# A change to a kernel

A Trainium2 kernel in raw Bass. Each change is traced through the code before it is run; then its result is given, and at the end why.

## The inputs

From the reference program:

~~~python
kernel_name = 'mk_adaln_d1_jaxref_r8_db7c1e'
~~~

The reference program's inputs, by name, type and shape:

~~~text
L0_attn_x: float32 [16, 256, 128]
L0_attn_Wqkv: float32 [128, 384]
L0_attn_bqkv: float32 [384]
L0_attn_Wln: float32 [128, 128]
L0_attn_bln: float32 [128]
L0_ffn_Wqkv: float32 [6, 128, 3072]
L0_ffn_q_scale: float32 [6, 64]
L0_ffn_k_scale: float32 [6, 64]
L0_ffn_Wo: float32 [6, 1024, 128]
L0_ffn_ln_g: float32 [6, 128]
L0_ffn_ln_b: float32 [6, 128]
L0_ffn_W1: float32 [6, 128, 682]
L0_ffn_b1: float32 [6, 682]
L0_ffn_W2: float32 [6, 341, 128]
L0_ffn_b2: float32 [6, 128]
L0_c: float32 [16, 128]
L0_wmod: float32 [128, 768]
~~~

## The kernel

This version passes the check below. Parts that the changes do not touch are left out, as marked.

~~~python
from contextlib import ExitStack
import numpy as np
import concourse.bass as bass
from concourse import mybir
F32 = mybir.dt.float32
BF16 = mybir.dt.bfloat16
ALU = mybir.AluOpType
ACT = mybir.ActivationFunctionType
AX_X = mybir.AxisListType.X
P = 128
BATCH, TOKENS, DIM = 16, 256, 128
DEPTH, HEADS, DIM_HEAD, WINDOW = 6, 16, 64, 32
INNER = HEADS * DIM_HEAD
DIM_INNER = int(DIM * 4 * 2 / 3)
QK_SCALE = 8.0
PAIRS = HEADS // 2
TILES = TOKENS // P
# ... lines 18 to 31 left out
LN_EXP_SET = "natural_log_exp_and_others"
SQRT_SET = "sqrt_and_others"
# ... lines 34 to 58 left out
def build(nc, t):
    with ExitStack() as ctx:
        def sb(name, shape, dt=F32):
            return ctx.enter_context(nc.sbuf_tensor(name, shape, dt))
        def sem(name):
            return ctx.enter_context(nc.semaphore(name))
        score_ps = [ctx.enter_context(nc.psum_tensor(f"score_ps{e}", [P, 512], F32)) for e in range(2)]
        ring_ps = [ctx.enter_context(nc.psum_tensor(f"ring_ps{i}", [P, 512], F32)) for i in range(2)]
        out_ps = [ctx.enter_context(nc.psum_tensor(f"out_ps{e}", [P, 512], F32)) for e in range(2)]
        turn_ps = ctx.enter_context(nc.psum_tensor("turn_ps", [P, 512], F32))
        small_ps = ctx.enter_context(nc.psum_tensor("small_ps", [P, 512], F32))
        norm2_ps = small_ps[:, 0:4 * HEADS].rearrange("p (t n) -> p t n", t=TILES)
        ident = sb("ident", [P, P])
# ... lines 72 to 76 left out
        mean_ones = sb("mean_ones", [P, P])
        center = sb("center", [P, P])
        ones_col = sb("ones_col", [P, 1])
        ones_row = sb("ones_row", [1, P])
        biases = sb("biases", [P, 2])
        ln_eps, zero_col = (biases[:, i:i + 1] for i in range(2))
# ... lines 83 to 92 left out
        x_all = sb("x_all", [P, BATCH * TOKENS])
        x1_all = sb("x1_all", [P, BATCH * TOKENS])
# ... lines 95 to 104 left out
        qt = [sb(f"qt{i}", [P, PAIRS, TOKENS]) for i in range(2)]
# ... lines 106 to 116 left out
        x1 = sb("x1", [P, TOKENS])
        xs1 = sb("xs1", [P, TOKENS])
        xc = sb("xc", [P, TOKENS])
        xc_sq = sb("xc_sq", [P, TOKENS])
        log_var = sb("log_var", [P, TOKENS])
        rstd = sb("rstd", [P, TOKENS])
        xn = sb("xn", [P, TOKENS])
# ... lines 124 to 130 left out
        mod = sb("mod", [P, BATCH, 6])
        mod_b = sb("mod_b", [P, 6])
        carved = [0]
        def carve(parts, *shape):
            size = int(np.prod(shape))
            room = WINDOWS * PAIRS * DIM_HEAD
            if carved[0] < room < carved[0] + size:
                carved[0] = room
            at_ = carved[0] % room
            view = v2[carved[0] // room][0:parts, :, :].rearrange("p w n -> p (w n)")[:, at_:at_ + size]
            carved[0] += size
            if len(shape) == 2:
                return view.rearrange("p (a b) -> p a b", b=shape[1])
            if len(shape) == 3:
                return view.rearrange("p (a b c) -> p a b c", b=shape[1], c=shape[2])
            return view
        w0 = carve(P, 3 * DIM)
        w_ln = carve(P, DIM)
        bias0 = carve(1, 3 * DIM)
# ... lines 150 to 156 stand in the diff
        qk_sum = carve(P, TILES, 2)
        qk_inv = carve(P, TILES, 2)
        qk_n = carve(P, TILES, 2, DIM)
        qk_nsq = carve(P, TILES, 2, DIM)
        q_n2 = carve(P, TILES)
        k_n2 = carve(P, 1)
        q_norm = carve(P, TILES)
        k_norm = carve(P, 1)
        q_r = carve(P, TILES)
        k_r = carve(P, 1)
        q_fin = carve(P, TILES, DIM)
        q_fin_t = carve(P, TOKENS)
        v_tok = carve(P, TILES, DIM)
# ... lines 170 to 175 stand in the diff
        mask = carve(P, TILES, KEYS)
        head_sel = carve(3 * HEADS, PAIRS, P)
        consts_landed = sem("consts_landed")
        x_landed = sem("x_landed")
        wqkv_landed = sem("wqkv_landed")
        wv_landed = sem("wv_landed")
        scales_landed = sem("scales_landed")
        late_landed = sem("late_landed")
        out_landed = sem("out_landed")
        consts_ready = sem("consts_ready")
        memset_done = sem("memset_done")
# ... lines 187 to 198 stand in the diff
            sem(n) for n in ("wrot_k_ready", "rk_parts", "b1_turned", "b1_ready", "v_made"))
        clamped, norms_ready, r_ready, rkt_ready, kn_ready, v_even_ready, v_odd_ready = (
            sem(n) for n in ("clamped", "norms_ready", "r_ready", "rkt_ready", "kn_ready", "v_even_ready",
                             "v_odd_ready"))
        s_ready, max_ready, nb_ready, exp_ready, inv_ready, turned, turned_copied, pv_ready, att_ready = (
            sem(n) for n in ("s_ready", "max_ready", "nb_ready", "exp_ready", "inv_ready", "turned", "turned_copied",
                             "pv_ready", "att_ready"))
        (wo_ready, x1_ready, xs1_ready, cen_ready, xcsq_ready, var_ready, log_ready, rstd_ready,
         xg_ready, w1_ready, gelu_ready, hidden_ready, w2_ready, x_ready) = (
            sem(n) for n in ("wo_ready", "x1_ready", "xs1_ready", "cen_ready", "xcsq_ready", "var_ready",
                             "log_ready", "rstd_ready", "xg_ready", "w1_ready", "gelu_ready",
                             "hidden_ready", "w2_ready", "x_ready"))
        e_fin, e_turned, e_out, e_mod = (sem(n) for n in ("e_fin", "e_turned", "e_out", "e_mod"))
        def at(g, per_batch, n=0):
            return g * per_batch + (CREDIT + n)
        def start_with_credit(eng, *sems):
            for s in sems:
                eng.sem_inc(s, CREDIT)
# ... lines 217 to 226 left out
        def walk(eng, step):
# ... lines 228 to 237 left out
            with eng.Fori(0, DEPTH - 1) as layer:
                g0 = layer * BATCH
                middle(g0)
                batch(step, g0 + (BATCH - 1), BATCH - 1, 1, b_ahead=0, new_layer=layer + 1)
                batch(step, g0 + BATCH, 0, 0, b_behind=BATCH - 1)
                step(("B1",), g0 + BATCH, 0, 0, layer + 1)
            g0 = (DEPTH - 1) * BATCH
            middle(g0)
            batch(step, g0 + (BATCH - 1), BATCH - 1, 1, ahead=False)
# ... lines 247 to 252 stand in the diff
            return w[:, col:col + INNER].rearrange("p (h a c) -> p h a c", a=2, c=HALF)
        def turn_index(s):
            return [x for x in SCHEDULE if x[0] in ("T", "OT")].index(s)
        def bank_of(s):
            if s in RING:
                return ring_ps[RING.index(s) % 2]
            return out_ps[A_KIND[s[1]][1] % 2]
        def alone(eng):
            eng.sem_inc(gates_passed, 1)
# ... lines 262 to 264 left out
        def _(sp):
            loads = [(ident[:, :], t["ident"]), (mask[:, :, :], t["mask"]), (head_ones[:, :], t["head_ones"]),
                     (head_sel[:, :, :], t["head_sel"]), (rotary[:, :, :], t["rotary"]),
                     (cond[:, :], t["L0_c"]), (wmod[:, :], t["L0_wmod"]), (w0[:, :], t["L0_attn_Wqkv"]),
                     (w_ln[:, :], t["L0_attn_Wln"]),
                     (bias0[:, :], t["L0_attn_bqkv"].rearrange("(a n) -> a n", a=1)),
                     (v_bias[:, :], t["L0_attn_bqkv"][2 * DIM:3 * DIM].rearrange("(p a) -> p a", a=1)),
                     (out_bias[:, :], t["L0_attn_bln"].rearrange("(p a) -> p a", a=1)),
                     (biases[:, :], t["biases"]),
                     (ones_row[:, :], t["ones_row"])]
            assert len(loads) == n_consts
            for dst, src in loads:
# ... lines 277 to 283 stand in the diff
                return t[name][bass.ds(layer, 1)]
            def column(name, layer, lo, hi):
                return row(name, layer)[:, lo:hi].rearrange("a (p o) -> (a p) o", o=1)
            with sp.Fori(0, DEPTH) as layer:
                sp.wait_ge(proj_ready, at(layer * BATCH, A_STEPS))
                sp.dma_start(wqkv[:, 0:2 * INNER], row("L0_ffn_Wqkv", layer)[:, :, 0:2 * INNER]
                             .rearrange("a p n -> (a p) n")).then_inc(wqkv_landed, 16)
                sp.wait_ge(tables_ready, at(layer, 1))
                for e in range(2):
                    for n, name in enumerate(("L0_ffn_q_scale", "L0_ffn_k_scale")):
# ... lines 294 to 300 left out
                sp.wait_ge(v_made, at(layer * BATCH, WINDOWS))
                sp.dma_start(wqkv[:, 2 * INNER:3 * INNER], row("L0_ffn_Wqkv", layer)[:, :, 2 * INNER:3 * INNER]
                             .rearrange("a p n -> (a p) n")).then_inc(wv_landed, 16)
                sp.wait_ge(x_ready, at(layer * BATCH + BATCH, 1))
                sp.dma_start(wo[:, :, :], row("L0_ffn_Wo", layer).rearrange("a (j p) n -> (a p) j n", p=P)
                             ).then_inc(late_landed, 16)
                sp.dma_start(w1[:, :], row("L0_ffn_W1", layer).rearrange("a p n -> (a p) n")).then_inc(late_landed, 16)
# ... lines 308 to 314 left out
                for n, name in enumerate(("L0_ffn_ln_g", "L0_ffn_ln_b", "L0_ffn_b2")):
                    sp.dma_start(ln_vecs[:, n:n + 1], column(name, layer, 0, DIM)).then_inc(late_landed, 16)
            out_dram = t["out"].rearrange("b (t p) c -> b p t c", p=P)
            with sp.Fori(0, BATCH) as b:
                sp.wait_ge(e_out, at(b, 1, 1))
                sp.dma_start(out_dram[bass.ds(b, 1), :, :, :].rearrange("a p t c -> (a p) t c"), x_out[:, :, :]
                             ).then_inc(out_landed, 16)
            sp.wait_ge(out_landed, 16 * BATCH + CREDIT)
        late_per_layer = 2 + 3 * FCHUNKS + 3
# ... lines 324 to 330 stand in the diff
            pool.memset(ones_col[:, :], 1.0)
# ... lines 332 to 337 stand in the diff
                    pool.wait_ge(proj_ready, at(g, A_STEPS))
                    alone(pool)
                    pool.tensor_copy(rk_bf[:, :, 0, :], rk[:, :, :]).then_inc(rk_parts, 1)
                    pool.wait_ge(rk_parts, at(g, 4, 1))
                    pool.tensor_tensor(rk_rest[:, :, :], rk[:, :, :], rk_bf[:, :, 0, :], ALU.subtract
                                       ).then_inc(rk_parts, 1)
                    pool.wait_ge(rk_parts, at(g, 4, 2))
                    alone(pool)
                    pool.tensor_copy(rk_bf[:, :, 1, :], rk_rest[:, :, :]).then_inc(rk_parts, 1)
                    pool.wait_ge(rk_parts, at(g, 4, 3))
                    pool.tensor_tensor(rk_bf[:, :, 2, :], rk_rest[:, :, :], rk_bf[:, :, 1, :], ALU.subtract
                                       ).then_inc(rk_parts, 1)
                if s[0] != "A":
                    return
                if s[1] == 0 and layer is not None:
# ... lines 353 to 359 left out
                    last.then_inc(tables_ready, 1)
                    for a in range(2):
                        last = pool.tensor_copy(w_halves(wrot, 0)[:, :, a, :], w_halves(wqkv, 0)[:, :, 1 - a, :])
                    last.then_inc(wrot_ready, 1)
                kind, n = A_KIND[s[1]]
                if kind == "qk":
                    pool.wait_ge(prod_ready, at(g, QK_STEPS, n + 1))
                    if n == 0:
                        pool.wait_ge(kn_ready, at(g, KN_STEPS))
                    dst = k_raw[:, n, :] if n < PAIRS else qt[parity][:, n - PAIRS, :]
                    pool.tensor_tensor(dst, prod[n % 2][:, 0, :], prod[n % 2][:, 1, :], ALU.add
                                       ).then_inc(rot_ready, 1)
            walk(pool, step)
# ... lines 373 to 428 stand in the diff
                if kind == "A":
                    what, n = A_KIND[s[1]]
                    if what == "qk":
                        act.wait_ge(prod_ready, at(g, QK_STEPS, n + 1))
                        act.wait_ge(norm2_ready, at(g, QK_STEPS, max(n - 1, 0)))
                        nc.scalar.activation(square[n % 2][:, :], bank_of(s)[:, 0:TOKENS], ACT.Square,
                                             bias=zero_col[:, :]).then_inc(sq_ready, 1)
                if kind == "V" and s[1] % 2 == 0:
                    act.wait_ge(v_made, at(g, WINDOWS, V_ORDER.index(s[1]) + 1))
                    nc.scalar.activation(v2[parity][:, s[1], :], bank_of(s)[:, :], ACT.Copy
                                         ).then_inc(v_even_ready, 1)
                if kind == "NS":
# ... lines 441 to 443 left out
                    nc.scalar.activation(norms_[:, :, HEADS * half:HEADS * (half + 1)],
                                         norm2[:, :, HEADS * half:HEADS * (half + 1)], ACT.Sqrt,
                                         bias=zero_col[:, :], scale=QK_SCALE ** -2 if half else 1.0
# ... lines 447 to 449 left out
                if kind == "E":
# ... lines 451 to 455 left out
                    for j in range(2 * part, 2 * part + 2):
                        for e in range(2):
                            h = 2 * j + e
                            last = nc.scalar.activation(
                                probs[i][:, j, e, :], score_ps[e][:, KEYS * j:KEYS * (j + 1)], ACT.Exp,
                                bias=neg_max[:, h:h + 1], scale=rq[parity][:, i, h:h + 1],
                                accum_out=sums[i][:, h:h + 1])
# ... lines 463 to 470 left out
                if kind == "VAR":
                    act.wait_ge(var_ready, at(g, 1, 1))
                    nc.scalar.activation(log_var[:, :], out_ps[0][:, TOKENS:2 * TOKENS], ACT.Ln, bias=ln_eps[:, :]
                                         ).then_inc(log_ready, 1)
                    act.wait_ge(log_ready, at(g, 1, 1))
                    act.wait_ge(xg_ready, at(g, 1))
                    nc.scalar.activation(rstd[:, :], log_var[:, :], ACT.Exp, bias=zero_col[:, :], scale=-0.5
                                         ).then_inc(rstd_ready, 1)
                if kind == "W1":
                    c = s[1]
                    size = FSIZE[c]
                    act.wait_ge(w1_ready, at(g, FCHUNKS, c + 1))
                    act.wait_ge(hidden_ready, at(g, FCHUNKS))
                    nc.scalar.activation(gate[0:size, c, :], out_ps[c % 2][0:size, TOKENS:2 * TOKENS], ACT.Gelu,
                                         bias=b1_full[0:size, 1, c:c + 1]).then_inc(gelu_ready, 1)
                    if c == FCHUNKS - 1:
                        nc.scalar.preload_act_table_set(LN_EXP_SET)
            walk(act, step)
            with act.Fori(0, BATCH) as b:
                act.wait_ge(e_turned, at(b, 1, 1))
                act.wait_ge(out_landed, b * 16 + CREDIT)
                nc.scalar.activation(x_out[:, :, :], turn_ps[:, 0:TOKENS].rearrange("p (t c) -> p t c", t=TILES),
                                     ACT.Copy).then_inc(e_out, 1)
        @block.vector
# ... lines 495 to 502 stand in the diff
            V.tensor_copy(ident_bf[:, :], ident[:, :])
            V.tensor_tensor(center[:, :], ident[:, :], mean_ones[:, :], ALU.subtract)
            V.tensor_copy(head_sel_bf[:, :, :], head_sel[:, :, :])
            for i in range(TILES):
# ... lines 507 to 510 left out
            V.tensor_scalar(cond_e[:, :], cond_e[:, :], 1.0, None, ALU.add).then_inc(c_dve, 1)
# ... lines 512 to 514 left out
            V.tensor_tensor(cond[:, :], cond[:, :], cond_e[:, :], ALU.mult).then_inc(c_dve, 1)
            dve.wait_ge(c_turned, 1)
            V.tensor_copy(cond_t[:, :], small_ps[:, 0:BATCH]).then_inc(c_copied, 1)
            dve.wait_ge(c_mod, 1)
            V.tensor_copy(mod[:, :, :].rearrange("p b m -> p m b"),
                          small_ps[:, 128:128 + 6 * BATCH].rearrange("p (m b) -> p m b", m=6)).then_inc(c_dve, 1)
            dve.wait_ge(c_dve, 4)
            n = 4
            for m in (2, 5):
                g_ = mod[:, :, m]
                V.tensor_scalar(mod_a[:, :, 0], g_, 0.0, 2.0, ALU.is_ge, ALU.mult)
                V.tensor_scalar(mod_a[:, :, 1], g_, -1.0, None, ALU.mult).then_inc(c_dve, 1)
                dve.wait_ge(c_dve, n + 1)
                V.tensor_scalar(mod_a[:, :, 2], mod_a[:, :, 0], -1.0, None, ALU.add)
                V.tensor_tensor(mod_a[:, :, 3], g_, mod_a[:, :, 1], ALU.max).then_inc(c_dve, 1)
                dve.wait_ge(c_dve, n + 2)
                V.tensor_scalar(mod_a[:, :, 4], mod_a[:, :, 3], 0.25, None, ALU.max).then_inc(c_dve, 1)
                dve.wait_ge(c_dve, n + 3)
                V.tensor_tensor(g_, mod_a[:, :, 4], mod_a[:, :, 2], ALU.mult).then_inc(c_dve, 1)
                dve.wait_ge(c_dve, n + 4)
                n += 4
# ... lines 536 to 600 stand in the diff
                    if layer is not None:
                        dve.wait_ge(wqkv_landed, layer * 16 + 16)
                        alone(dve)
                        for a in range(2):
                            last = V.tensor_copy(w_halves(wrot, INNER)[:, :, a, :],
                                                 w_halves(wqkv, INNER)[:, :, 1 - a, :])
                        last.then_inc(wrot_k_ready, 1)
                    dve.wait_ge(x_ready, at(g, 1, 1))
# ... lines 609 to 614 left out
                if kind == "A":
                    what, n = A_KIND[s[1]]
                    if s[1] == 0 and layer is not None:
                        dve.wait_ge(tables_ready, at(layer, 1, 1))
                    if what == "qk":
                        dve.wait_ge(proj_ready, at(g, A_STEPS, s[1] + 1))
                        dve.wait_ge(rot_ready, at(g, QK_STEPS, max(n - 1, 0)))
# ... lines 622 to 664 left out
                if kind in ("T", "OT"):
# ... lines 666 to 668 left out
                    src = turn_ps[:, :].rearrange("p (j c) -> p j c", c=P)
# ... lines 670 to 711 left out
                if kind == "W1":
                    c = s[1]
                    size = FSIZE[c]
                    dve.wait_ge(gelu_ready, at(g, FCHUNKS, c + 1))
                    dve.wait_ge(w2_ready, at(g, 1))
                    V.scalar_tensor_tensor(out=hidden[0:size, c, :], in0=out_ps[c % 2][0:size, 0:TOKENS],
                                           scalar=b1_full[0:size, 0, c:c + 1], in1=gate[0:size, c, :], op0=ALU.add,
                                           op1=ALU.mult).then_inc(hidden_ready, 1)
                if kind == "W2":
                    dve.wait_ge(w2_ready, at(g, 1, 1))
                    V.scalar_tensor_tensor(out=x_all[:, columns(b)], in0=turn_ps[:, 0:TOKENS], scalar=ln_vecs[:, 2:3],
                                           in1=x1[:, :], op0=ALU.add, op1=ALU.add).then_inc(x_ready, 1)
            walk(dve, step)
            dve.wait_ge(x_ready, at(BATCH * (DEPTH + 1), 1))
            with dve.Fori(0, BATCH) as b:
                dve.wait_ge(e_fin, at(b, 1))
                dve.wait_ge(e_turned, at(b, 1))
                alone(dve)
                V.tensor_copy(mod_b[:, :], mod[:, bass.ds(b, 1), :].rearrange("p a m -> p (a m)")).then_inc(e_mod, 1)
                dve.wait_ge(e_mod, at(b, 1, 1))
                V.scalar_tensor_tensor(out=x_fin[:, :], in0=x_all[:, columns(b)], scalar=mod_b[:, 5:6],
                                       in1=x1_all[:, columns(b)], op0=ALU.mult, op1=ALU.add).then_inc(e_fin, 1)
# ... lines 734 to 740 stand in the diff
            pe.wait_ge(memset_done, 1)
            pe.wait_ge(consts_ready, 1)
            pe.wait_ge(c_dve, 3)
            pe.transpose(small_ps[:, 0:BATCH], cond[:, :], ident[0:BATCH, 0:BATCH]).then_inc(c_turned, 1)
            pe.wait_ge(c_copied, 1)
            for m in range(6):
# ... lines 747 to 795 stand in the diff
                    if n < 2:
                        pe.wait_ge(att_ready, at(g, TILES))
                    else:
                        pe.wait_ge(kn_ready, at(g, KN_STEPS, n - 1))
                    return
# ... lines 801 to 820 left out
            def step(s, g, b, parity, layer):
# ... lines 822 to 886 left out
                if kind in ("T", "OT"):
# ... lines 888 to 892 left out
                    if kind == "T":
                        pe.wait_ge(exp_ready, at(g, TILES * PARTS, PARTS * i + 2 * (c + 1)))
                        src = probs[i]
                    else:
                        pe.wait_ge(att_ready, at(g, TILES, i + 1))
                        src = att[i]
# ... lines 899 to 971 left out
def shape_constants():
# ... lines 973 to 977 left out
    scale = base[None, :] ** ((pos - TOKENS // 2) / (WINDOW // 2)).astype(np.float64)[:, None]
# ... lines 979 to 1017 left out
~~~

## The check

Each version is built for the chip and then run in the instruction-level simulator with its race detector on. The run must end, and the outputs must be finite and agree with the reference within bounds. A version can fail by a data race, a semaphore race, a deadlock, NaN or inf, wrong values, a read of memory that it has not written, or a refusal by the build. The simulator fills memory that was never written with NaN and refuses most reads of bytes that still belong to an earlier tile. The race detector takes semaphore waits and drains, with what follows from them, as order. Queue order serves between TensorE's matmuls and transposes, except in the row-tile case below; on another engine it does not order a compute instruction's write after an earlier compute instruction's read, whatever the distance. It also counts as data races, when nothing orders them, two engines on one PSUM bank and 32-partition quadrant, reads included; two matmuls from different row tiles of one tiling mode into one bank and quadrant; and two Pool instructions in which different Q7 cores both read or both write the same 16 partitions, the cores being counted from each operand's start partition. A wait on an engine's compute instruction covers its earlier compute instructions. Most reads of SBUF or PSUM bytes last written under another tensor's name are refused, padding included.

## Change 1, to the kernel above

~~~diff
--- before.py
+++ after.py
@@ -150,7 +150,6 @@
         v_bias = carve(P, 1)
         out_bias = carve(P, 1)
         x_in = carve(P, TILES, DIM)
-        x0 = carve(P, TOKENS)
         h0 = carve(P, TOKENS)
         qk_mean = carve(P, TILES, 2)
         qk_sq = carve(P, TILES, 2, DIM)
@@ -170,6 +169,9 @@
         kv = carve(P, DIM)
         vt2 = carve(P, TOKENS)
         branch = carve(P, TOKENS)
+        pair_x, pair_xc, pair_sq, pair_log = (qt[0][:, 2 * i:2 * i + 2, :].rearrange("p a c -> p (a c)")
+                                              for i in range(4))
+        pair_rstd, pair_xn = (qt[1][:, 2 * i:2 * i + 2, :].rearrange("p a c -> p (a c)") for i in range(2))
         x_fin = xn
         x_out = log_var[:, :].rearrange("p (t c) -> p t c", t=TILES)
         mod_a = carve(P, BATCH, 6)
@@ -187,12 +189,12 @@
         gates_passed = sem("gates_passed")
         wrot_ready, tables_ready = sem("wrot_ready"), sem("tables_ready")
         c_exp, c_dve, c_turned, c_copied, c_mod = (sem(n) for n in ("c_exp", "c_dve", "c_turned", "c_copied", "c_mod"))
-        (p_turned, p_x0, p_mod, p_mu, p_xc, p_xcsq, p_var, p_log, p_rstd, p_xn, p_h, p_qkv, p_mean, p_sq, p_inv, p_n,
-         p_nsq, p_kcol, p_n2, p_norm, p_r, p_qfin, p_qturned, p_qcopied, p_vtok, p_kvps, p_kv, p_t2, p_vt2, p_wln,
-         p_branch, p_x1, p_scaled) = (
+        (l_turned, l_x0, l_kept, l_mod, l_mu, l_xc, l_sq, l_var, l_log, l_rstd, l_xn, l_h) = (
+            sem("l_" + n) for n in "turned x0 kept mod mu xc sq var log rstd xn h".split())
+        (p_qkv, p_mean, p_sq, p_inv, p_n, p_nsq, p_kcol, p_n2, p_norm, p_r, p_qfin, p_qturned, p_qcopied, p_vtok,
+         p_kvps, p_kv, p_t2, p_vt2, p_wln, p_branch, p_x1, p_kept) = (
             sem("p_" + n) for n in
-            ("turned x0 mod mu xc xcsq var log rstd xn h qkv mean sq inv n nsq kcol n2 norm r qfin qturned qcopied "
-             "vtok kvps kv t2 vt2 wln branch x1 scaled").split())
+            ("qkv mean sq inv n nsq kcol n2 norm r qfin qturned qcopied vtok kvps kv t2 vt2 wln branch x1 kept").split())
         xs_ready, proj_ready, prod_ready, sq_ready, rot_ready, norm2_ready = (
             sem(n) for n in ("xs_ready", "proj_ready", "prod_ready", "sq_ready", "rot_ready", "norm2_ready"))
         wrot_k_ready, rk_parts, b1_turned, b1_ready, v_made = (
@@ -247,6 +249,15 @@
             for s in SCHEDULE:
                 if s[0] in BEHIND:
                     step(s, g0 + (BATCH - 1), BATCH - 1, 1, None)
+        def first_block(eng, body):
+            body(-1, True, False, False)
+            body(0, True, True, False)
+            with eng.Fori(0, BATCH - 2) as x:
+                body(x + 1, True, True, True)
+            body(BATCH - 1, False, True, True)
+            body(BATCH, False, False, True)
+        def sides(first, second):
+            return slice(0 if first else TOKENS, 2 * TOKENS if second else TOKENS)
         def columns(b):
             return bass.ds(b * TOKENS, TOKENS)
         def w_halves(w, col):
@@ -277,7 +288,7 @@
                 sp.dma_start(dst, src).then_inc(consts_landed, 16)
             x_dram = t["L0_attn_x"].rearrange("b (t p) c -> b p t c", p=P)
             with sp.Fori(0, BATCH) as b:
-                sp.wait_ge(p_turned, at(b, 1))
+                sp.wait_ge(l_turned, at(b, 1))
                 sp.dma_start(x_in[:, :, :], x_dram[bass.ds(b, 1), :, :, :].rearrange("a p t c -> (a p) t c")
                              ).then_inc(x_landed, 16)
             def row(name, layer):
@@ -324,7 +335,7 @@
         scales_per_layer = 12
         @block.gpsimd
         def _(pool):
-            start_with_credit(pool, rk_parts, rot_ready, tables_ready, wrot_ready)
+            start_with_credit(pool, l_kept, p_kept, rk_parts, rot_ready, tables_ready, wrot_ready)
             pool.memset(xs[:, :], 0.0)
             pool.memset(xs1[:, :], 0.0)
             pool.memset(mean_ones[:, :], 1.0 / DIM)
@@ -332,6 +343,16 @@
             for i in range(2):
                 last = pool.memset(kt[i][:, :, 0:WINDOW], 0.0)
             last.then_inc(memset_done, 1)
+            def first_body(i, first, attend, second):
+                if first:
+                    pool.wait_ge(l_x0, at(i + 1, 1, 1))
+                    alone(pool)
+                    pool.tensor_copy(x_all[:, columns(i + 1)], pair_x[:, 0:TOKENS]).then_inc(l_kept, 1)
+                if attend:
+                    pool.wait_ge(p_x1, at(i, 1, 1))
+                    alone(pool)
+                    pool.tensor_copy(x1_all[:, columns(i)], pair_x[:, TOKENS:2 * TOKENS]).then_inc(p_kept, 1)
+            first_block(pool, first_body)
             def step(s, g, b, parity, layer):
                 if s == ("NR", 0):
                     pool.wait_ge(r_ready, at(g, 2, 1))
@@ -373,56 +394,66 @@
         @block.scalar
         def _(act):
             start_with_credit(act, sq_ready, norms_ready, v_even_ready, exp_ready, xcsq_ready,
-                              log_ready, rstd_ready, gelu_ready, p_x0, p_xcsq, p_log, p_rstd, p_sq, p_nsq, p_norm,
+                              log_ready, rstd_ready, gelu_ready, l_x0, l_sq, l_log, l_rstd, p_sq, p_nsq, p_norm,
                               p_qcopied, p_vtok, p_vt2, e_out)
             act.wait_ge(consts_landed, 16 * n_consts)
             nc.scalar.activation(cond_e[:, :], cond[:, :], ACT.Exp, bias=zero_col[0:BATCH, :], scale=-1.0
                                  ).then_inc(c_exp, 1)
             act.wait_ge(memset_done, 1)
-            with act.Fori(0, BATCH) as b:
-                act.wait_ge(p_turned, at(b, 1, 1))
-                act.wait_ge(p_scaled, at(b, 1))
-                nc.scalar.activation(x0[:, :], turn_ps[:, 0:TOKENS], ACT.Copy).then_inc(p_x0, 1)
-                for r in range(2):
-                    act.wait_ge(p_xc, at(b, 2, r + 1))
-                    act.wait_ge(p_var, at(b, 2, r))
-                    nc.scalar.activation(xc_sq[:, :], xc[:, :], ACT.Square, bias=zero_col[:, :]).then_inc(p_xcsq, 1)
-                    act.wait_ge(p_var, at(b, 2, r + 1))
-                    nc.scalar.activation(log_var[:, :], out_ps[1][:, TOKENS:2 * TOKENS], ACT.Ln, bias=ln_eps[:, :]
-                                         ).then_inc(p_log, 1)
-                    act.wait_ge(p_log, at(b, 2, r + 1))
-                    act.wait_ge(p_xn, at(b, 2, r))
-                    nc.scalar.activation(rstd[:, :], log_var[:, :], ACT.Exp, bias=zero_col[:, :], scale=-0.5
-                                         ).then_inc(p_rstd, 1)
-                    if r == 1:
-                        break
-                    for i in range(TILES):
-                        act.wait_ge(p_mean, at(b, 1, 1))
+            nc.scalar.preload_act_table_set(LN_EXP_SET)
+            def first_body(i, first, attend, second):
+                k = i + 1
+                side = sides(first, second)
+                if first:
+                    act.wait_ge(l_turned, at(k, 1, 1))
+                    act.wait_ge(l_kept, at(k, 1))
+                    act.wait_ge(l_xc, at(k, 1))
+                    nc.scalar.activation(pair_x[:, 0:TOKENS], score_ps[0][:, 0:TOKENS], ACT.Copy).then_inc(l_x0, 1)
+                if attend:
+                    act.wait_ge(p_mean, at(i, 1, 1))
+                    alone(act)
+                    for tile in range(TILES):
                         for n in range(2):
-                            last = nc.scalar.activation(qk_sq[:, i, n, :], ring_ps[i][:, DIM * n:DIM * (n + 1)],
-                                                        ACT.Square, bias=qk_mean[:, i, n:n + 1],
-                                                        accum_out=qk_sum[:, i, n:n + 1])
+                            last = nc.scalar.activation(qk_sq[:, tile, n, :], ring_ps[tile][:, DIM * n:DIM * (n + 1)],
+                                                        ACT.Square, bias=qk_mean[:, tile, n:n + 1],
+                                                        accum_out=qk_sum[:, tile, n:n + 1])
                     last.then_inc(p_sq, 1)
-                    act.wait_ge(p_kvps, at(b, 1))
-                    for i in range(TILES):
-                        last = nc.scalar.activation(v_tok[:, i, :], ring_ps[i][:, 2 * DIM:3 * DIM], ACT.Copy)
+                    act.wait_ge(p_kvps, at(i, 1))
+                    for tile in range(TILES):
+                        last = nc.scalar.activation(v_tok[:, tile, :], ring_ps[tile][:, 2 * DIM:3 * DIM], ACT.Copy)
                     last.then_inc(p_vtok, 1)
-                    act.wait_ge(p_n, at(b, 1, 1))
-                    for i in range(TILES):
-                        nc.scalar.activation(qk_nsq[:, i, 0, :], qk_n[:, i, 0, :], ACT.Square, bias=zero_col[:, :],
-                                             accum_out=q_n2[:, i:i + 1])
-                        last = nc.scalar.activation(qk_nsq[:, i, 1, :], qk_n[:, i, 1, :], ACT.Square,
+                act.wait_ge(l_xc, at(k, 1, 1))
+                act.wait_ge(l_var, at(k, 1))
+                nc.scalar.activation(pair_sq[:, side], pair_xc[:, side], ACT.Square, bias=zero_col[:, :]
+                                     ).then_inc(l_sq, 1)
+                if attend:
+                    act.wait_ge(p_n, at(i, 1, 1))
+                    for tile in range(TILES):
+                        nc.scalar.activation(qk_nsq[:, tile, 0, :], qk_n[:, tile, 0, :], ACT.Square,
+                                             bias=zero_col[:, :], accum_out=q_n2[:, tile:tile + 1])
+                        last = nc.scalar.activation(qk_nsq[:, tile, 1, :], qk_n[:, tile, 1, :], ACT.Square,
                                                     bias=zero_col[:, :])
                     last.then_inc(p_nsq, 1)
-                    act.wait_ge(p_n2, at(b, 1, 1))
+                act.wait_ge(l_var, at(k, 1, 1))
+                nc.scalar.activation(pair_log[:, side], score_ps[1][:, side], ACT.Ln, bias=ln_eps[:, :]
+                                     ).then_inc(l_log, 1)
+                act.wait_ge(l_log, at(k, 1, 1))
+                act.wait_ge(l_xn, at(k, 1))
+                nc.scalar.activation(pair_rstd[:, side], pair_log[:, side], ACT.Exp, bias=zero_col[:, :], scale=-0.5
+                                     ).then_inc(l_rstd, 1)
+                if attend:
+                    nc.scalar.preload_act_table_set(SQRT_SET)
+                    act.wait_ge(p_n2, at(i, 1, 1))
                     nc.scalar.activation(q_norm[:, :], q_n2[:, :], ACT.Sqrt, bias=zero_col[:, :])
                     nc.scalar.activation(k_norm[:, :], k_n2[:, :], ACT.Sqrt, bias=zero_col[:, :]
                                          ).then_inc(p_norm, 1)
-                    act.wait_ge(p_qturned, at(b, 1, 1))
+                    nc.scalar.preload_act_table_set(LN_EXP_SET)
+                    act.wait_ge(p_qturned, at(i, 1, 1))
                     nc.scalar.activation(q_fin_t[:, :], turn_ps[:, 0:TOKENS], ACT.Copy).then_inc(p_qcopied, 1)
-                    act.wait_ge(p_t2, at(b, 1, 1))
+                    act.wait_ge(p_t2, at(i, 1, 1))
                     nc.scalar.activation(vt2[:, :], out_ps[0][:, 0:TOKENS], ACT.Identity, bias=v_bias[:, :]
                                          ).then_inc(p_vt2, 1)
+            first_block(act, first_body)
             act.wait_ge(x_ready, at(BATCH, 1))
             def step(s, g, b, parity, layer):
                 kind = s[0]
@@ -495,8 +526,8 @@
         def _(dve):
             start_with_credit(dve, r_ready, v_odd_ready, p_r, xs_ready, prod_ready, clamped, rkt_ready, kn_ready, max_ready, nb_ready, inv_ready,
                               turned_copied, att_ready, x1_ready, xs1_ready, xg_ready, wrot_k_ready, b1_ready, hidden_ready, x_ready,
-                              p_mod, p_xc, p_xn, p_h, p_mean, p_inv, p_n, p_n2, p_qfin, p_kv, p_branch, p_x1,
-                              p_scaled, e_fin, e_mod, out_landed)
+                              l_mod, l_xc, l_xn, l_h, p_mean, p_inv, p_n, p_n2, p_qfin, p_kv, p_branch, p_x1,
+                              e_fin, e_mod, out_landed)
             V = nc.vector
             dve.wait_ge(consts_landed, 16 * n_consts)
             dve.wait_ge(memset_done, 1)
@@ -536,65 +567,73 @@
             for m in (1, 4):
                 V.tensor_scalar(mod[:, :, m], mod[:, :, m], 1.0, None, ALU.add).then_inc(c_dve, 1)
             dve.wait_ge(c_dve, n + 2)
-            with dve.Fori(0, BATCH) as b:
-                dve.wait_ge(p_scaled, at(b, 1))
-                V.tensor_copy(mod_b[:, :], mod[:, bass.ds(b, 1), :].rearrange("p a m -> p (a m)")).then_inc(p_mod, 1)
-                dve.wait_ge(p_x0, at(b, 1, 1))
-                for r, src in enumerate((x0, x1)):
-                    dve.wait_ge(p_mu, at(b, 2, r + 1))
-                    V.tensor_tensor(xc[:, :], src[:, :], out_ps[1][:, 0:TOKENS], ALU.subtract).then_inc(p_xc, 1)
-                    dve.wait_ge(p_rstd, at(b, 2, r + 1))
-                    V.tensor_tensor(xn[:, :], xc[:, :], rstd[:, :], ALU.mult).then_inc(p_xn, 1)
-                    dve.wait_ge(p_xn, at(b, 2, r + 1))
-                    dve.wait_ge(p_mod, at(b, 1, 1))
-                    if r == 1:
-                        V.tensor_scalar(x_all[:, columns(b)], xn[:, :], mod_b[:, 4:5], mod_b[:, 3:4], ALU.mult,
-                                        ALU.add).then_inc(x_ready, 1)
-                        break
-                    V.tensor_scalar(h0[:, :], xn[:, :], mod_b[:, 1:2], mod_b[:, 0:1], ALU.mult, ALU.add
-                                    ).then_inc(p_h, 1)
-                    dve.wait_ge(p_qkv, at(b, 1, 1))
-                    for i in range(TILES):
-                        last = V.tensor_reduce(qk_inv[:, i, :],
-                                               ring_ps[i][:, 0:2 * DIM].rearrange("p (n c) -> p n c", n=2), AX_X,
+            def first_body(i, first, attend, second):
+                k = i + 1
+                side = sides(first, second)
+                for here, b, lo, hi, used in ((first, i + 1, 0, 2, l_h), (attend, i, 2, 3, p_branch),
+                                              (second, i - 1, 3, 5, x_ready)):
+                    if here:
+                        dve.wait_ge(used, at(b, 1))
+                        last = V.tensor_copy(mod_b[:, lo:hi], mod[:, bass.ds(b, 1), lo:hi].rearrange("p a m -> p (a m)"))
+                last.then_inc(l_mod, 1)
+                if attend:
+                    dve.wait_ge(p_qkv, at(i, 1, 1))
+                    for tile in range(TILES):
+                        last = V.tensor_reduce(qk_inv[:, tile, :],
+                                               ring_ps[tile][:, 0:2 * DIM].rearrange("p (n c) -> p n c", n=2), AX_X,
                                                ALU.add)
                     last.then_inc(p_inv, 1)
-                    dve.wait_ge(p_inv, at(b, 3, 1))
-                    V.tensor_scalar(qk_mean[:, :, :], qk_inv[:, :, :], -1.0 / DIM, None, ALU.mult
-                                    ).then_inc(p_mean, 1)
-                    dve.wait_ge(p_sq, at(b, 1, 1))
+                    dve.wait_ge(p_inv, at(i, 3, 1))
+                    V.tensor_scalar(qk_mean[:, :, :], qk_inv[:, :, :], -1.0 / DIM, None, ALU.mult).then_inc(p_mean, 1)
+                dve.wait_ge(l_mu, at(k, 1, 1))
+                dve.wait_ge(l_sq, at(k, 1))
+                V.tensor_tensor(pair_xc[:, side], pair_x[:, side], out_ps[1][:, side], ALU.subtract).then_inc(l_xc, 1)
+                if attend:
+                    dve.wait_ge(p_sq, at(i, 1, 1))
                     V.tensor_scalar(qk_inv[:, :, :], qk_sum[:, :, :], SUM_EPS, None, ALU.add).then_inc(p_inv, 1)
-                    dve.wait_ge(p_inv, at(b, 3, 2))
+                    dve.wait_ge(p_inv, at(i, 3, 2))
                     V.reciprocal(qk_inv[:, :, :], qk_inv[:, :, :]).then_inc(p_inv, 1)
-                    dve.wait_ge(p_inv, at(b, 3, 3))
-                    for i in range(TILES):
+                    dve.wait_ge(p_inv, at(i, 3, 3))
+                    for tile in range(TILES):
                         for n in range(2):
-                            last = V.tensor_scalar(qk_n[:, i, n, :], qk_sq[:, i, n, :], qk_inv[:, i, n:n + 1], None,
-                                                   ALU.mult)
+                            last = V.tensor_scalar(qk_n[:, tile, n, :], qk_sq[:, tile, n, :],
+                                                   qk_inv[:, tile, n:n + 1], None, ALU.mult)
                     last.then_inc(p_n, 1)
-                    dve.wait_ge(p_nsq, at(b, 1, 1))
+                    dve.wait_ge(p_nsq, at(i, 1, 1))
                     V.tensor_scalar(q_n2[:, :], q_n2[:, :], NORM_EPS2, None, ALU.max)
-                    dve.wait_ge(p_kcol, at(b, 1, 1))
+                    dve.wait_ge(p_kcol, at(i, 1, 1))
                     V.tensor_scalar(k_n2[:, :], small_ps[:, 0:1], NORM_EPS2, None, ALU.max).then_inc(p_n2, 1)
-                    dve.wait_ge(p_norm, at(b, 1, 1))
+                dve.wait_ge(l_rstd, at(k, 1, 1))
+                V.tensor_tensor(pair_xn[:, side], pair_xc[:, side], pair_rstd[:, side], ALU.mult).then_inc(l_xn, 1)
+                dve.wait_ge(l_xn, at(k, 1, 1))
+                dve.wait_ge(l_mod, at(k, 1, 1))
+                if first:
+                    V.tensor_scalar(h0[:, :], pair_xn[:, 0:TOKENS], mod_b[:, 1:2], mod_b[:, 0:1], ALU.mult, ALU.add
+                                    ).then_inc(l_h, 1)
+                if second:
+                    V.tensor_scalar(x_all[:, columns(i - 1)], pair_xn[:, TOKENS:2 * TOKENS], mod_b[:, 4:5],
+                                    mod_b[:, 3:4], ALU.mult, ALU.add).then_inc(x_ready, 1)
+                if attend:
+                    dve.wait_ge(p_norm, at(i, 1, 1))
                     V.reciprocal(q_r[:, :], q_norm[:, :])
                     V.reciprocal(k_r[:, :], k_norm[:, :]).then_inc(p_r, 1)
-                    dve.wait_ge(p_r, at(b, 1, 1))
-                    for i in range(TILES):
-                        last = V.tensor_scalar(q_fin[:, i, :], qk_n[:, i, 0, :], q_r[:, i:i + 1], None, ALU.mult)
+                    dve.wait_ge(p_r, at(i, 1, 1))
+                    for tile in range(TILES):
+                        last = V.tensor_scalar(q_fin[:, tile, :], qk_n[:, tile, 0, :], q_r[:, tile:tile + 1], None,
+                                               ALU.mult)
                     last.then_inc(p_qfin, 1)
-                    dve.wait_ge(p_kvps, at(b, 1, 1))
+                    dve.wait_ge(p_kvps, at(i, 1, 1))
                     V.tensor_scalar(kv[:, :], small_ps[:, DIM:2 * DIM], k_r[:, :], float(TOKENS) ** -0.5, ALU.mult,
                                     ALU.mult).then_inc(p_kv, 1)
-                    dve.wait_ge(p_wln, at(b, 1, 1))
+                    dve.wait_ge(p_wln, at(i, 1, 1))
                     V.tensor_scalar(branch[:, :], turn_ps[:, 0:TOKENS], out_bias[:, :], mod_b[:, 2:3], ALU.add,
                                     ALU.mult).then_inc(p_branch, 1)
-                    dve.wait_ge(p_branch, at(b, 1, 1))
-                    V.tensor_tensor(x1[:, :], branch[:, :], x0[:, :], ALU.add).then_inc(p_x1, 1)
-                    dve.wait_ge(p_x1, at(b, 1, 1))
-                    V.tensor_copy(x1_all[:, columns(b)], x1[:, :])
-                dve.wait_ge(x_ready, at(b, 1, 1))
-                V.tensor_copy(xn[0:1, 0:1], xn[0:1, 0:1]).then_inc(p_scaled, 1)
+                    dve.wait_ge(p_branch, at(i, 1, 1))
+                    dve.wait_ge(l_kept, at(i, 1, 1))
+                    dve.wait_ge(p_kept, at(i, 1))
+                    V.tensor_tensor(pair_x[:, TOKENS:2 * TOKENS], branch[:, :], x_all[:, columns(i)], ALU.add
+                                    ).then_inc(p_x1, 1)
+            first_block(dve, first_body)
             def step(s, g, b, parity, layer):
                 kind = s[0]
                 if kind == "XS":
@@ -734,7 +773,7 @@
         @block.tensor
         def _(pe):
             start_with_credit(pe, v_made, proj_ready, norm2_ready, s_ready, turned, pv_ready, wo_ready, cen_ready,
-                              b1_turned, var_ready, w1_ready, w2_ready, p_turned, p_mu, p_var, p_qkv, p_kcol, p_qturned, p_kvps,
+                              b1_turned, var_ready, w1_ready, w2_ready, l_turned, l_mu, l_var, p_qkv, p_kcol, p_qturned, p_kvps,
                               p_t2, p_wln, e_turned)
             mm = nc.tensor.matmul
             pe.wait_ge(consts_landed, 16 * n_consts)
@@ -747,49 +786,59 @@
                 last = mm(small_ps[:, 128 + BATCH * m:128 + BATCH * (m + 1)], wmod[:, DIM * m:DIM * (m + 1)],
                           cond_t[:, :], start=True, stop=True)
             last.then_inc(c_mod, 1)
-            with pe.Fori(0, BATCH) as b:
-                pe.wait_ge(x_landed, b * 16 + 16)
-                pe.wait_ge(p_branch, at(b, 1))
-                for i in range(TILES):
-                    last = pe.transpose(turn_ps[:, P * i:P * (i + 1)], x_in[:, i, :], ident[:, :])
-                last.then_inc(p_turned, 1)
-                for r, src in enumerate((x0, x1)):
-                    if r == 0:
-                        pe.wait_ge(p_x0, at(b, 1, 1))
-                    else:
-                        pe.wait_ge(p_x1, at(b, 1, 1))
-                    mm(out_ps[1][:, 0:TOKENS], mean_ones[:, :], src[:, :], start=True, stop=True).then_inc(p_mu, 1)
-                    pe.wait_ge(p_xcsq, at(b, 2, r + 1))
-                    mm(out_ps[1][:, TOKENS:2 * TOKENS], mean_ones[:, :], xc_sq[:, :], start=True, stop=True
-                       ).then_inc(p_var, 1)
-                    if r == 1:
-                        break
-                    pe.wait_ge(p_h, at(b, 1, 1))
-                    for i in range(TILES):
-                        mm(ring_ps[i][:, 0:3 * DIM], h0[:, P * i:P * (i + 1)], w0[:, :], start=True, stop=False)
-                        last = mm(ring_ps[i][:, 0:3 * DIM], ones_row[:, :], bias0[:, :], start=False, stop=True)
+            def first_body(i, first, attend, second):
+                k = i + 1
+                if first:
+                    pe.wait_ge(x_landed, k * 16 + 16)
+                    pe.wait_ge(l_x0, at(k, 1))
+                    alone(pe)
+                    for tile in range(TILES):
+                        last = pe.transpose(score_ps[0][:, P * tile:P * (tile + 1)], x_in[:, tile, :], ident[:, :])
+                    last.then_inc(l_turned, 1)
+                if attend:
+                    pe.wait_ge(l_h, at(i, 1, 1))
+                    for tile in range(TILES):
+                        mm(ring_ps[tile][:, 0:3 * DIM], h0[:, P * tile:P * (tile + 1)], w0[:, :], start=True,
+                           stop=False)
+                        last = mm(ring_ps[tile][:, 0:3 * DIM], ones_row[:, :], bias0[:, :], start=False, stop=True)
                     last.then_inc(p_qkv, 1)
                     mm(out_ps[0][:, 0:TOKENS], w0[:, 2 * DIM:3 * DIM], h0[:, :], start=True, stop=False)
-                    pe.wait_ge(p_nsq, at(b, 1, 1))
-                    pe.wait_ge(p_vtok, at(b, 1, 1))
-                    for i in range(TILES):
-                        last = mm(small_ps[:, 0:1], qk_nsq[:, i, 1, :], ones_col[:, :], start=(i == 0),
-                                  stop=(i == TILES - 1))
-                    last.then_inc(p_kcol, 1)
-                    pe.wait_ge(p_n2, at(b, 1, 1))
-                    for i in range(TILES):
-                        last = mm(small_ps[:, DIM:2 * DIM], qk_n[:, i, 1, :], v_tok[:, i, :], start=(i == 0),
-                                  stop=(i == TILES - 1))
-                    last.then_inc(p_kvps, 1)
-                    pe.wait_ge(p_qfin, at(b, 1, 1))
-                    for i in range(TILES):
-                        last = pe.transpose(turn_ps[:, P * i:P * (i + 1)], q_fin[:, i, :], ident[:, :])
-                    last.then_inc(p_qturned, 1)
-                    pe.wait_ge(p_qcopied, at(b, 1, 1))
-                    pe.wait_ge(p_kv, at(b, 1, 1))
-                    mm(out_ps[0][:, 0:TOKENS], kv[:, :], q_fin_t[:, :], start=False, stop=True).then_inc(p_t2, 1)
-                    pe.wait_ge(p_vt2, at(b, 1, 1))
-                    mm(turn_ps[:, 0:TOKENS], w_ln[:, :], vt2[:, :], start=True, stop=True).then_inc(p_wln, 1)
+                pe.wait_ge(l_xc, at(k, 1))
+                if second:
+                    pe.wait_ge(p_x1, at(k, 1, -1))
+                    last = mm(out_ps[1][:, TOKENS:2 * TOKENS], mean_ones[:, :], pair_x[:, TOKENS:2 * TOKENS],
+                              start=True, stop=True)
+                if first:
+                    pe.wait_ge(l_x0, at(k, 1, 1))
+                    last = mm(out_ps[1][:, 0:TOKENS], mean_ones[:, :], pair_x[:, 0:TOKENS], start=True, stop=True)
+                last.then_inc(l_mu, 1)
+                pe.wait_ge(l_sq, at(k, 1, 1))
+                pe.wait_ge(l_log, at(k, 1))
+                side = sides(first, second)
+                mm(score_ps[1][:, side], mean_ones[:, :], pair_sq[:, side], start=True, stop=True).then_inc(l_var, 1)
+                if not attend:
+                    return
+                pe.wait_ge(p_nsq, at(i, 1, 1))
+                pe.wait_ge(p_vtok, at(i, 1, 1))
+                for tile in range(TILES):
+                    last = mm(small_ps[:, 0:1], qk_nsq[:, tile, 1, :], ones_col[:, :], start=(tile == 0),
+                              stop=(tile == TILES - 1))
+                last.then_inc(p_kcol, 1)
+                pe.wait_ge(p_n2, at(i, 1, 1))
+                for tile in range(TILES):
+                    last = mm(small_ps[:, DIM:2 * DIM], qk_n[:, tile, 1, :], v_tok[:, tile, :], start=(tile == 0),
+                              stop=(tile == TILES - 1))
+                last.then_inc(p_kvps, 1)
+                pe.wait_ge(p_qfin, at(i, 1, 1))
+                for tile in range(TILES):
+                    last = pe.transpose(turn_ps[:, P * tile:P * (tile + 1)], q_fin[:, tile, :], ident[:, :])
+                last.then_inc(p_qturned, 1)
+                pe.wait_ge(p_qcopied, at(i, 1, 1))
+                pe.wait_ge(p_kv, at(i, 1, 1))
+                mm(out_ps[0][:, 0:TOKENS], kv[:, :], q_fin_t[:, :], start=False, stop=True).then_inc(p_t2, 1)
+                pe.wait_ge(p_vt2, at(i, 1, 1))
+                mm(turn_ps[:, 0:TOKENS], w_ln[:, :], vt2[:, :], start=True, stop=True).then_inc(p_wln, 1)
+            first_block(pe, first_body)
             def bank_free(g, s):
                 if s not in RING:
                     n = A_KIND[s[1]][1]
~~~

### Trace

1. Hunks in order.
   - Carve: `x0` goes. `pair_x, pair_xc, pair_sq, pair_log` view `qt[0]`; `pair_rstd, pair_xn` view `qt[1]`.
   - Semaphores: twelve `l_` names and 22 `p_` names, `p_kept` new, `p_scaled` gone.
   - `first_block` and `sides` are added.
   - SP: `x_in` loads wait on `l_turned`.
   - Pool: copies into `x_all` and `x1_all`.
   - ACT: bodies over `score_ps[0]`, `score_ps[1]`, `ring_ps`, `turn_ps`, `out_ps[0]`, plus table preloads.
   - DVE: pipelined body, `mod_b` copied in column ranges.
   - PE: transposes into `score_ps[0]`, means in `out_ps[1]`, variances in `score_ps[1]`.

2. Carve and views. `qt[i]` is [P, 8, 256], so four slices of two rows fill `qt[0]` and two fit in `qt[1]`; each is a contiguous 512 columns. Without `x0` the carve reaches 3863 after `kv`; `vt2` (256) would cross 4096 and moves to it, so `branch` ends at 4608. With `x0`, `kv` crossed and `branch` ended at 4736. The total falls.

3. Credits. Pool credits `l_kept, p_kept`; ACT `l_x0, l_sq, l_log, l_rstd`; DVE `l_mod, l_xc, l_xn, l_h`; PE `l_turned, l_mu, l_var`. That makes 13: all twelve `l_` names and `p_kept`. The other `p_` names are credited by their producers in the four lists. No name has two producing engines.

4. Counts, C being the credit. Bodies run for i = -1, 0, 1..14, 15, 16, so k = 0..17. `first` holds for k = 0..15, `attend` for i = 0..15, `second` for i = 1..16. In the last `first`, `x_landed` is awaited at 256, which is 16 loads. In body 16, `at(k, 1, -1)` is C+16, met by 16 `p_x1`. `x_ready` ends at C+16, as the ACT wait `at(BATCH, 1)` expects.

5. Body -1. PE transposes; ACT waits `l_turned` C+1 with `l_kept` and `l_xc` at C, copies, and `l_x0` becomes C+1. PE forms the mean, DVE `pair_xc`, ACT the square, PE the variance, ACT log and `rstd`, DVE `pair_xn` and `h0`. `sides` gives 0:256. Nothing waits on a later body.

6. Body 0: can the interleaving lock? PE transposes batch 1, then waits `l_h` C+1, met by body -1, and issues QKV. DVE needs `p_qkv`, gives `p_mean`; ACT has copied x and gives `p_sq`, `p_vtok`. DVE computes `pair_xc` before waiting on `p_sq`; ACT's square waits `l_xc` C+2. DVE reaches `p_n`, ACT gives `p_nsq`, and PE, past the variance, gives `p_kcol`. ACT does not need `p_n2` until after `l_rstd`; DVE gives `p_n2` before it waits on `l_rstd`. `p_norm`, `p_qfin`, `p_qturned`, `p_t2`, `p_wln`, `p_branch`, `p_x1` follow. DVE's `l_kept` C+1 came from Pool's body -1. No cycle.

7. A middle body, i=5, k=6: `l_h` C+6 came in body 4; `p_x1` C+5 came from batch 4; Pool waits `l_x0` C+7 then `p_x1` C+6. Side is 0:512. Body 15 takes 256:512 and skips batch 16; body 16 only finishes batch 15.

8. Is the first half of `pair_x` overwritten early? ACT waits `l_kept` at k (Pool's read) and `l_xc` at k (DVE's read, itself after `l_mu`, PE's read). The second half: DVE has waited `p_kept` at i, so Pool copied batch i-1; PE's mean read precedes `l_mu`; DVE's own `pair_xc` read is ordered by `l_xc` → ACT square → `l_rstd`.

9. `x_all[:, columns(i)]`: Pool writes, DVE reads after `l_kept`, and DVE overwrites it in body i+1. A write after a read on DVE needs more than queue order. PE's `pe.wait_ge(p_x1, at(k, 1, -1))` precedes `l_mu`, which DVE awaits before that write.

10. Same-engine reuse elsewhere. `pair_log`: the Exp read reaches DVE through `l_rstd`, then `l_xc`, which ACT awaits before the next Ln. `pair_xn`: its h0 read is followed by PE's `l_h` wait and `l_mu`; its `x_all` read by the `x_ready` wait at the next `mod_b` copy. `branch` is covered by `p_x1` → `l_mu`. `mod_b` ranges wait on `l_h`, `p_branch`, `x_ready` respectively. `q_n2`: sqrt → `p_norm` → DVE → next `p_n`. `qk_n`, `q_fin`, `kv` are all read before `p_wln`, awaited by DVE.

11. `h0` for batch i+1 is written in body i while QKV of batch i may read it? All its matmuls, including the one into `out_ps[0]`, are issued before the one that gives `l_mu`; the Trainium skill's TensorE page states that matmuls complete in program order. DVE has waited `l_mu`.

12. PSUM banks. `score_ps[0]`: PE waits `l_x0` at k. `score_ps[1]`: `l_log` at k. `out_ps[1]`: `l_xc` at k; its two start matmuls use disjoint columns and accumulate nothing, so the cleared bits described on the skill's PSUM page do no harm. `out_ps[0]` stays open through `start=False`, and no other matmul enters that bank; ACT's read is closed by `p_vt2`. The `ring_ps` reduction precedes `p_mean`, and `p_vtok` precedes the next QKV. `turn_ps` once relied on the removed PE wait for `p_branch`; now `p_qfin` of the next body is a later DVE instruction than the branch, so it covers it. `small_ps` is closed by `p_n2` and `p_kv`.

13. The last Pool copy. Nobody waits for `p_kept` C+16. Pool itself later writes `qt[0][:, 1, :]`, the bytes it read. That write waits `prod_ready`, and DVE's product waits `rot_ready` at n-1; since `qt` begins at n = 8, at least seven later Pool rotations are then complete and cover the copy. DVE's final read of `x1_all` is likewise behind `rot_ready`.

14. Other `pair_*` readers end before DVE's last `x_ready` through `l_rstd` and `l_xn`, and Pool's `prod_ready` wait lies behind DVE. Removed writes of `xc, rstd, log_var, xn` matter only if the walk reads them unwritten; it writes `log_var` and `rstd` itself, and no printed walk line reads `xc` or `xn`, though walk lines are left out.

15. Operands: Pool touches SBUF only; PE reads SBUF only. Sqrt lies between preloads of the two sets, and Ln and Exp share `natural_log_exp_and_others`. Values: `h0` takes `mod_b` columns 0:2 of batch i+1, `branch` column 2 of i, `x_all` columns 3:5 of i-1, as before. The reason for `alone` is not printed; the old `mod_b` copy also went without it.

16. No fault remains. The riskiest access is Pool's last `pair_x` copy against its own `qt[0]` write, closed by `dve.wait_ge(rot_ready, at(g, QK_STEPS, max(n - 1, 0)))`. The forecast is a pass, with the residue in left-out walk lines.

Verdict before the run: it passes the check (chance of passing: 80 in 100).

### Result

The version passed the check.

## Why change 1 passed

A near version failed with a data race:

~~~text
RaceCondition: Single-core race (core 0)
WRITE(mod_b) without proper synchronization with prior op READ(mod_b) which is DVE instruction #42, but this WRITE is only synchronized with DVE instructions through #41.
Prior Instruction I-2729 : DVE TensorScalarPtr wait:S[l_mod]>=2 out=[dt.float32@v2_0_set+1154:[[4096, 128], [1, 256]]] in=[dt.float32@qt1_set+512:[[2048, 128], [1, 256]], dt.float32@mod_b_set+1:[[6, 128], [1, 1]], dt.float32@mod_b_set:[[6, 128], [1, 1]]] op0=AluOpType.mult reverse0=False op1=AluOpType.add reverse1=False apply_transpose=False is_tensor_scalar_addr=False is_scalar_tensor_tensor=False is_tensor_tensor_scan=False negate_second_output=False  update:S[l_h]++1
[cut]
~~~

From that version to this one:

~~~diff
--- before.py
+++ after.py
@@ -571,6 +571,8 @@
                 k = i + 1
                 side = sides(first, second)
-                for here, b, lo, hi in ((first, i + 1, 0, 2), (attend, i, 2, 3), (second, i - 1, 3, 5)):
+                for here, b, lo, hi, used in ((first, i + 1, 0, 2, l_h), (attend, i, 2, 3, p_branch),
+                                              (second, i - 1, 3, 5, x_ready)):
                     if here:
+                        dve.wait_ge(used, at(b, 1))
                         last = V.tensor_copy(mod_b[:, lo:hi], mod[:, bass.ds(b, 1), lo:hi].rearrange("p a m -> p (a m)"))
                 last.then_inc(l_mod, 1)
~~~

The easiest place to break was `mod_b`. It is one buffer refilled on DVE at the top of every body, while the previous body's DVE instructions read it as scalars. By the check's stated rule, DVE queue order does not order a write after an earlier read.

`dve.wait_ge(used, at(b, 1))` supplies the order for each column range:
- Columns 0:2 wait on `l_h`, raised by the `h0` instruction that read them.
- Column 2 waits on `p_branch`.
- Columns 3:5 wait on `x_ready`.

In body 0 the first wait is `l_h` at C+1, C being the credit, and body -1's `h0` write meets it. In body 1, `p_branch` is awaited at C+1, from batch 0, and `x_ready` only at C, since columns 3:5 have no reader yet.

The near version lacks exactly that wait. Its message names the prior read: DVE instruction #42, reading `mod_b` elements 0 and 1, writing `h0` and updating `l_h`. The write was ordered only through #41, likely the `pair_xn` multiply, which the `l_xn` wait covers. The printed part of the message gives no id for the write; it is likely body 0's copy into `mod_b[:, 0:2]`.

Two other new hazards, on `pair_x` and `x_all`, are closed by `l_kept`, `p_kept`, `l_xc` and the `p_x1` → `l_mu` chain.

On a chip. No chip run of this version is shown, and a pass in the simulator leaves that open.

The trace in hindsight. The forecast was right. Step 10 decided the point that the near version failed on: "`mod_b` ranges wait on `l_h`, `p_branch`, `x_ready` respectively". It took one clause and gave no counts; the values are C+i+1, C+i and C+i-1 in body i, each met by the previous reader. Step 16 instead named Pool's last `pair_x` copy as riskiest.

The carve sums, the 13 credits and the body 5 values all recount.

Steps 13 and 14 leaned partly on walk lines left out. The pass settles for the simulator the open doubt over whether the walk reads `xc` or `xn` unwritten.

To carry over. When a loop is pipelined and a small per-batch scalar buffer is refilled at the top of each body, check that every refilled column range stands behind a wait or a drain from which its last reader's completion follows, even when reader and writer share the DVE queue.
